# Adapter loads moved to the GpSimd queue, rank-factor rows repacked through DRAM, and the first batch's rank products postponed on TensorE

A Trainium2 kernel in raw Bass, reviewed for correctness before it was run.

## The reference

~~~python
import numpy as np
import jax
import jax.numpy as jnp
def _softmax(x, axis=-1):
    return jax.nn.softmax(x, axis=axis)
def _gelu(x):
    return jax.nn.gelu(x, approximate=True)
def _silu(x):
    return jax.nn.silu(x)
def _sigmoid(x):
    return jax.nn.sigmoid(x)
def _layernorm(x, axis=-1, eps=1e-05):
    m = jnp.mean(x, axis=axis, keepdims=True)
    v = jnp.var(x, axis=axis, keepdims=True)
    return (x - m) / jnp.sqrt(v + eps)
def _scatter_add(tgt, idx, src, axis=0):
    return tgt.at[idx].add(src)
def _segment_sum(src, seg, n):
    return jax.ops.segment_sum(src, seg, n)
kernel_name = 'mk_cond_resid_d2_seqx_r4_6747dd'
def setup_inputs(seed: int=0):
    np.random.seed(seed)
    _w = jnp.asarray
    def _rec_inputs():
        import jax
        import jax.numpy as jnp
        _rk = jax.random.key(seed)
        x = -0.000125 + 0.9999 * jax.random.normal(jax.random.fold_in(_rk, 1), (8, 256, 1024), jnp.float32)
        _lenS = 256 - jax.random.randint(jax.random.fold_in(_rk, 7), (8,), 0, max(1, 256 // 4) + 1, jnp.int32)
        _lenS2 = 256 - jax.random.randint(jax.random.fold_in(_rk, 8), (8,), 0, max(1, 256 // 4) + 1, jnp.int32)
        itok_B_0_23 = jax.random.randint(jax.random.fold_in(_rk, 11), (8,), 0, 24, jnp.int32)
        itok_B_6_15 = jax.random.randint(jax.random.fold_in(_rk, 12), (8,), 6, 16, jnp.int32)
        return (x, itok_B_0_23, itok_B_6_15)
    x, itok_B_0_23, itok_B_6_15 = _rec_inputs()
    def _L0_cond_setup():
        import jax, jax.numpy as jnp
        import numpy as np
        R = 16
        ALPHA = 32
        SCALING = ALPHA / R
        SLOTS = 32
        IN_F = 1024
        OUT_F = 1024
        B, T = (8, 256)
        key = jax.random.key(seed)
        k1, k2, k3, k4, k5, k6 = jax.random.split(key, 6)
        x = jax.random.normal(k1, (B, T, IN_F), dtype=jnp.float32)
        adapter_mapping = jax.random.randint(k2, (B,), 0, SLOTS, dtype=jnp.int32)
        W = jax.random.normal(k3, (OUT_F, IN_F), dtype=jnp.float32) * 0.02
        b = jax.random.normal(k4, (OUT_F,), dtype=jnp.float32) * 0.02
        lora_As = jax.random.normal(k5, (SLOTS, IN_F, R), dtype=jnp.float32) * 0.02
        lora_Bs = jax.random.normal(k6, (SLOTS, R, OUT_F), dtype=jnp.float32) * 0.02
        return {'x': x, 'adapter_mapping': adapter_mapping, 'W': W, 'b': b, 'lora_As': lora_As, 'lora_Bs': lora_Bs}
    _L0_cond_all = _L0_cond_setup()
    _L0_cond_in = {k: v for k, v in _L0_cond_all.items() if k in ('W', 'b', 'lora_As', 'lora_Bs')}
    del _L0_cond_all
    def _L1_cond_setup():
        import jax, jax.numpy as jnp
        import numpy as np
        B, S, D_IN, D_OUT = (4, 512, 1024, 1024)
        RANK, MAX_LORAS = (16, 32)
        key = jax.random.key(seed)
        ks = jax.random.split(key, 6)
        x = jax.random.normal(ks[0], (B, S, D_IN), dtype=jnp.float32)
        adapter_ids = jax.random.randint(ks[1], (B,), 0, MAX_LORAS)
        base_weight = jax.random.normal(ks[2], (D_OUT, D_IN), dtype=jnp.float32) * D_IN ** (-0.5)
        base_bias = jax.random.normal(ks[3], (D_OUT,), dtype=jnp.float32) * 0.01
        lora_A_w = jax.random.normal(ks[4], (MAX_LORAS, RANK, D_IN), dtype=jnp.float32) * D_IN ** (-0.5)
        lora_B_w = jax.random.normal(ks[5], (MAX_LORAS, D_OUT, RANK), dtype=jnp.float32) * RANK ** (-0.5)
        return {'x': x, 'adapter_ids': adapter_ids, 'base_weight': base_weight, 'base_bias': base_bias, 'lora_A_w': lora_A_w, 'lora_B_w': lora_B_w}
    _L1_cond_all = _L1_cond_setup()
    _L1_cond_in = {k: v for k, v in _L1_cond_all.items() if k in ('base_weight', 'base_bias', 'lora_A_w', 'lora_B_w')}
    del _L1_cond_all
    return {'x': x, 'itok_B_0_23': itok_B_0_23, 'itok_B_6_15': itok_B_6_15, 'L0_cond_W': _L0_cond_in['W'], 'L0_cond_b': _L0_cond_in['b'], 'L0_cond_lora_As': _L0_cond_in['lora_As'], 'L0_cond_lora_Bs': _L0_cond_in['lora_Bs'], 'L1_cond_base_weight': _L1_cond_in['base_weight'], 'L1_cond_base_bias': _L1_cond_in['base_bias'], 'L1_cond_lora_A_w': _L1_cond_in['lora_A_w'], 'L1_cond_lora_B_w': _L1_cond_in['lora_B_w']}
def reference(x, itok_B_0_23, itok_B_6_15, L0_cond_W, L0_cond_b, L0_cond_lora_As, L0_cond_lora_Bs, L1_cond_base_weight, L1_cond_base_bias, L1_cond_lora_A_w, L1_cond_lora_B_w):
    import jax
    import jax.numpy as jnp
    def _L0_cond_ref(x, adapter_mapping, W, b, lora_As, lora_Bs):
        import jax, jax.numpy as jnp
        import numpy as np
        R = 16
        ALPHA = 32
        SCALING = ALPHA / R
        SLOTS = 32
        IN_F = 1024
        OUT_F = 1024
        B, T = (8, 256)
        base_out = jnp.einsum('bti,oi->bto', x, W) + b
        A = lora_As[adapter_mapping]
        Bm = lora_Bs[adapter_mapping]
        lora_h = jnp.einsum('bti,bir->btr', x, A)
        lora_out = jnp.einsum('btr,bro->bto', lora_h, Bm)
        return base_out + lora_out * SCALING
    def _L1_cond_ref(x, adapter_ids, base_weight, base_bias, lora_A_w, lora_B_w):
        import jax, jax.numpy as jnp
        import numpy as np
        B, S, D_IN, D_OUT = (4, 512, 1024, 1024)
        RANK, MAX_LORAS = (16, 32)
        result = jnp.einsum('bsd,od->bso', x, base_weight) + base_bias
        A = lora_A_w[adapter_ids]
        Bw = lora_B_w[adapter_ids]
        h = jnp.einsum('bsd,brd->bsr', x, A)
        lora_out = jnp.einsum('bsr,bor->bso', h, Bw)
        result = result + lora_out
        return result.astype(x.dtype)
    x = x + _L0_cond_ref(x, itok_B_0_23, L0_cond_W, L0_cond_b, L0_cond_lora_As, L0_cond_lora_Bs)
    x = x + _L1_cond_ref(x, itok_B_6_15, L1_cond_base_weight, L1_cond_base_bias, L1_cond_lora_A_w, L1_cond_lora_B_w)
    return x
_drawn_inputs = setup_inputs
def setup_inputs(seed=0):
    import zlib
    import numpy as np
    out = dict(_drawn_inputs(seed))
    spreads = {}
    factors = {'L0_cond_b': 4.125, 'L1_cond_base_bias': 8.0}
    for name, (base, spread) in spreads.items():
        noise = np.random.default_rng([zlib.crc32(name.encode()), seed]).standard_normal(out[name].shape)
        drawn = base * np.exp(spread * noise) if base else spread * noise
        out[name] = jnp.asarray(drawn.astype(out[name].dtype))
    for name, factor in factors.items():
        out[name] = (out[name] * factor).astype(out[name].dtype)
    return out
~~~

## The kernel before

This version passed the check below.

~~~python
from contextlib import ExitStack
import concourse.bass as bass
from concourse import mybir
F32 = mybir.dt.float32
F32R = mybir.dt.float32r
I32 = mybir.dt.int32
ALU = mybir.AluOpType
ACT = mybir.ActivationFunctionType
P = 128
HALF = 512
STAGE_SLOTS = 3
BANKS_D = 6
FIRST_M = 3
DMA = 16
def lora_pair(nc, xT, W0, W1T, A0, B0T, A1T, B1, b0, b1, idx0, idx1, out):
    B, _, KT, T = xT.shape
    D = KT * P
    NH = D // HALF
    RK = A0.shape[-1]
    SLOTS = A0.shape[0]
    BR = B * RK
    assert BR == P and NH == 2 and T == 2 * P and B % 2 == 0
    QT = T // P
    STACK = 6 * RK + 2
    AUX_ST = FIRST_M
    with ExitStack() as ctx:
        def sb(name, shape, dt):
            return ctx.enter_context(nc.sbuf_tensor(name, shape, dt))
        def sem(name):
            return ctx.enter_context(nc.semaphore(name))
        w0_hi = sb("w0_hi", [P, KT, D], F32R)
        w0_lo = sb("w0_lo", [P, KT, D], F32R)
        w1 = sb("w1", [P, 2 * KT * D], F32R)
        w1_hi = w1[:, 0:KT * D].rearrange("p (k n) -> p k n", k=KT)
        w1_lo = w1[:, KT * D:2 * KT * D].rearrange("p (k n) -> p k n", k=KT)
        stage = sb("stage", [P, STAGE_SLOTS, 2 * D], F32)
        a1 = sb("a1", [P, KT, 2 * BR], F32R)
        b0w = sb("b0w", [P, KT, 2 * BR + 2], F32R)
        g_all = sb("g_all", [P, KT, BR], F32)
        AA_W = KT * 4 * RK + 4 * RK
        aa = sb("aa", [P, 2, AA_W], F32R)
        a0_raw = sb("a0_raw", [P, 2, KT * RK], F32)
        x_first = sb("x_first", [P, 2, KT * T], F32R)
        rows = sb("rows", [P, 4, HALF], F32)
        bias_sum = rows[:, 0:2, :].rearrange("p a n -> p (a n)")
        b1_raw = rows[:, 2:4, :].rearrange("p a n -> p (a n)")
        scratch = sb("scratch", [P, 2 * BR + 2], F32)
        s_t = sb("s_t", [P, BR], F32)
        h_sum = sb("h_sum", [2 * RK, T], F32)
        t_blk = sb("t_blk", [P, B], F32)
        ident = sb("ident", [P, P], F32)
        same_batch = sb("same_batch", [P, B, RK], F32)
        ones_b = sb("ones_b", [P, B], F32)
        b0_raw = sb("b0_raw", [P, KT], F32)
        t_sum = sb("t_sum", [P, 1], F32)
        idx = sb("idx", [1, 2 * B], I32)
        rb = w1[0:STACK, 0:B * D].rearrange("p (b n) -> p b n", b=B)
        at = B * D
        x_second = w1[:, at:at + 2 * KT * T].rearrange("p (s n) -> p s n", s=2)
        at += 2 * KT * T
        h_stack = [w1[:, at + s * T:at + (s + 1) * T] for s in range(2)]
        at += 2 * T
        c_hl = w1[0:B, at:at + 2 * D].rearrange("p (s n) -> p s n", s=2)
        at += 2 * D
        assert at <= 2 * KT * D
        x_hi = [v[:, 0, :].rearrange("p (k t) -> p k t", k=KT) for v in (x_first, x_second)]
        x_lo = [v[:, 1, :].rearrange("p (k t) -> p k t", k=KT) for v in (x_first, x_second)]
        r_hl = a1[:, :, :].rearrange("p k n -> p (k n)").rearrange("p (s n) -> p s n", s=2)
        b1_hl = b0w[:, :, :].rearrange("p k n -> p (k n)")[:, 0:2 * D].rearrange("p (s n) -> p s n", s=2)
        banks = [ctx.enter_context(nc.psum_tensor(f"bank{i}", [P, HALF], F32)) for i in range(8)]
        h_tmp = scratch[0:32, 0:T]
        w0_landed = [sem(f"w0_landed{s}") for s in range(STAGE_SLOTS)]
        w1_landed = [sem(f"w1_landed{s}") for s in range(STAGE_SLOTS)]
        lora_landed = sem("lora_landed")
        b1_landed = sem("b1_landed")
        idx_landed = sem("idx_landed")
        b0_landed = sem("b0_landed")
        bias1_landed = sem("bias1_landed")
        x_landed = [sem(f"x_landed{s}") for s in range(2)]
        a0_landed = [sem(f"a0_landed{s}") for s in range(2)]
        rb_landed = sem("rb_landed")
        stored = [sem(f"stored{s}") for s in range(4)]
        ident_made = sem("ident_made")
        masks_made = sem("masks_made")
        bias_zeroed = sem("bias_zeroed")
        diag_added = sem("diag_added")
        hi_made = sem("hi_made")
        lo_made = sem("lo_made")
        lora_hi = sem("lora_hi")
        lora_lo = sem("lora_lo")
        d_summed = sem("d_summed")
        d_hi = sem("d_hi")
        d_lo = sem("d_lo")
        aux_summed = sem("aux_summed")
        aux_copied = sem("aux_copied")
        aux_done = sem("aux_done")
        bias_step = sem("bias_step")
        st_step = sem("st_step")
        r_summed = sem("r_summed")
        c_summed = sem("c_summed")
        rc_hi = sem("rc_hi")
        b1_hi_made = sem("b1_hi_made")
        rc_lo = sem("rc_lo")
        ones_set = sem("ones_set")
        pad_set = sem("pad_set")
        aa_hi = sem("aa_hi")
        aa_ready = sem("aa_ready")
        x_hi_made = sem("x_hi_made")
        x_ready = sem("x_ready")
        h_summed = sem("h_summed")
        h_moved = sem("h_moved")
        h_added = sem("h_added")
        h_hi = sem("h_hi")
        h_ready = sem("h_ready")
        out_summed = sem("out_summed")
        out_copied = sem("out_copied")
        block = ctx.enter_context(nc.Block())
        items = [("w", k) for k in range(6)] + [("lora", 0)] + [("w", k) for k in range(6, KT)]
        LORA_ITEM = 6
        weights_to = [sum(kind == "w" for kind, _ in items[:i + 1]) for i in range(len(items))]
        slot_uses = [sum(kind == "w" and j % STAGE_SLOTS == i % STAGE_SLOTS
                         for j, (kind, _) in enumerate(items[:i + 1])) for i in range(len(items))]
        def stage_w(i, which):
            return stage[:, i % STAGE_SLOTS, which * D:(which + 1) * D]
        def stage_lora(which):
            return stage_w(LORA_ITEM, which).rearrange("p (k n) -> p k n", k=KT)
        def stage_consumed(eng, i):
            if items[i][0] == "w":
                eng.wait_ge(lo_made, 2 * weights_to[i])
            else:
                eng.wait_ge(lora_lo, 3)
        @block.sync
        def _(sp):
            def load_w(i, k):
                s = i % STAGE_SLOTS
                if i >= STAGE_SLOTS:
                    stage_consumed(sp, i - STAGE_SLOTS)
                sp.dma_start(stage_w(i, 0), W0[k * P:(k + 1) * P, :]).then_inc(w0_landed[s], DMA)
                sp.dma_start(stage_w(i, 1), W1T[k * P:(k + 1) * P, :]).then_inc(w1_landed[s], DMA)
            def load_x(s, b):
                sp.dma_start(stage[:, s, :], xT[bass.ds(b, 1), :, :, :].rearrange("b p k t -> p (b k t)")
                             ).then_inc(x_landed[s], DMA)
            def load_a0(s, b, free=None):
                slot = sp.value_load(idx[0:1, bass.ds(b, 1)], min_val=0, max_val=SLOTS - 1)
                if free is not None:
                    sp.wait_ge(aa_ready, free)
                sp.dma_start(a0_raw[:, s, :], A0[bass.ds(slot, 1), :, :, :].rearrange("s p k r -> p (s k r)")
                             ).then_inc(a0_landed[s], DMA)
            for i in range(LORA_ITEM):
                load_w(i, items[i][1])
                if i == 0:
                    sp.dma_start(idx[0:1, 0:B], idx0).then_inc(idx_landed, DMA)
                    sp.dma_start(idx[0:1, B:2 * B], idx1).then_inc(idx_landed, DMA)
                    sp.dma_start(b0_raw[:, :], b0).then_inc(b0_landed, DMA)
            sp.wait_ge(idx_landed, 2 * DMA)
            stage_consumed(sp, LORA_ITEM - STAGE_SLOTS)
            with sp.Fori(0, B) as b:
                i0 = sp.value_load(idx[0:1, bass.ds(b, 1)], min_val=0, max_val=SLOTS - 1)
                i1 = sp.value_load(idx[0:1, bass.ds(b + B, 1)], min_val=0, max_val=SLOTS - 1)
                sp.dma_start(stage_w(LORA_ITEM, 0)[:, bass.ds(b * BR, BR)],
                             A1T[bass.ds(i1, 1), :, :, :].rearrange("s p k r -> p (s k r)")).then_inc(lora_landed, DMA)
                sp.dma_start(stage_w(LORA_ITEM, 1)[:, bass.ds(b * BR, BR)],
                             B0T[bass.ds(i0, 1), :, :, :].rearrange("s p k r -> p (s k r)")).then_inc(lora_landed, DMA)
            for i in range(LORA_ITEM + 1, len(items)):
                load_w(i, items[i][1])
            for b in range(B):
                i1 = sp.value_load(idx[0:1, B + b:B + b + 1], min_val=0, max_val=SLOTS - 1)
                sp.dma_start(b1_raw[b * RK:(b + 1) * RK, :],
                             B1[bass.ds(i1, 1), :, :].rearrange("s r n -> (s r) n")).then_inc(b1_landed, DMA)
            sp.wait_ge(bias_zeroed, 1)
            sp.dma_start(bias_sum[0:1, :], b1).then_inc(bias1_landed, DMA)
            stage_consumed(sp, LORA_ITEM)
            load_x(0, 0)
            load_a0(0, 0)
            stage_consumed(sp, LORA_ITEM + 1)
            load_x(1, 1)
            load_a0(1, 1)
            def words(v):
                return v.bitcast(F32)
            sp.wait_ge(rc_lo, 3 * NH)
            for b in range(B):
                for g, part in enumerate((0, 1, 0)):
                    for j, src in enumerate((r_hl, b1_hl)):
                        r0 = (2 * g + j) * RK
                        sp.dma_start(words(rb[r0:r0 + RK, b, :]), words(src[b * RK:(b + 1) * RK, part, :])).then_inc(rb_landed, DMA)
            for part in range(2):
                sp.dma_start(words(rb[6 * RK + part:6 * RK + part + 1, :, :]), words(c_hl[:, part, :])).then_inc(rb_landed, DMA)
            with sp.Fori(1, B // 2) as i:
                for s in range(2):
                    sp.wait_ge(x_ready, i * 2 + (s - 1))
                    load_x(s, i * 2 + s)
                    load_a0(s, i * 2 + s, i * 2 + (s - 1))
        RB_DMAS = 6 * B + 2
        @block.gpsimd
        def _(pool):
            nc.gpsimd.memset(ident[:, :], 0.0).then_inc(ident_made, 1)
            pool.wait_ge(ident_made, 1)
            nc.gpsimd.affine_select(out=ident[:, :], in_=ident[:, :], compare_op=ALU.not_equal, fill=1.0, base=0,
                                    pattern=[[-1, P]], channel_multiplier=1).then_inc(ident_made, 1)
            nc.gpsimd.memset(ones_b[:, :], 1.0)
            nc.gpsimd.memset(same_batch[:, :, :], 1.0).then_inc(masks_made, 1)
            pool.wait_ge(masks_made, 1)
            nc.gpsimd.affine_select(out=same_batch[:, :, :], in_=same_batch[:, :, :], compare_op=ALU.is_ge, fill=0.0,
                                    base=0, pattern=[[-RK, B], [0, RK]], channel_multiplier=1).then_inc(masks_made, 1)
            pool.wait_ge(masks_made, 2)
            nc.gpsimd.affine_select(out=same_batch[:, :, :], in_=same_batch[:, :, :], compare_op=ALU.is_ge, fill=0.0,
                                    base=RK - 1, pattern=[[RK, B], [0, RK]], channel_multiplier=-1
                                    ).then_inc(masks_made, 1)
        @block.scalar
        def _(act):
            def high_w(i):
                k, n, s = items[i][1], weights_to[i], i % STAGE_SLOTS
                act.wait_ge(diag_added, 2 * n - 1)
                nc.scalar.copy(w0_hi[:, :, k * P:(k + 1) * P],
                               stage_w(i, 0).rearrange("p (m c) -> p m c", m=KT)).then_inc(hi_made, 1)
                act.wait_ge(diag_added, 2 * n)
                nc.scalar.copy(w1_hi[:, k, :], stage_w(i, 1)).then_inc(hi_made, 1)
            def high_lora():
                act.wait_ge(lora_landed, 2 * B * DMA)
                for which, to in ((0, a1), (1, b0w)):
                    nc.scalar.copy(to[:, :, 0:BR].rearrange("p k (b r) -> p b k r", b=B),
                                   stage_w(LORA_ITEM, which).rearrange("p (b k r) -> p b k r", b=B, k=KT)
                                   ).then_inc(lora_hi, 1)
                act.wait_ge(b0_landed, DMA)
                nc.scalar.copy(b0w[:, :, 2 * BR], b0_raw[:, :]).then_inc(lora_hi, 1)
            def aux_copy(j):
                act.wait_ge(aux_summed, j + 1)
                if j >= 1:
                    act.wait_ge(aux_done, j)
                n = 2 * BR + 2 if j == AUX_ST else BR
                nc.scalar.copy(scratch[:, 0:n], banks[6 + j % 2][:, 0:n]).then_inc(aux_copied, 1)
            def high_d(m):
                if m >= FIRST_M:
                    act.wait_ge(d_summed, NH * (m - FIRST_M + 1))
                for h in range(NH):
                    nc.scalar.copy(w0_hi[:, m, h * HALF:(h + 1) * HALF], banks[(NH * m + h) % BANKS_D][:, :]
                                   ).then_inc(d_hi, 1)
            for i in range(len(items)):
                if items[i][0] == "w":
                    high_w(i)
                else:
                    high_lora()
            for m in range(FIRST_M):
                aux_copy(m)
                high_d(m)
            aux_copy(AUX_ST)
            for m in range(FIRST_M, KT):
                aux_copy(m + 1)
                high_d(m)
            for h in range(NH):
                act.wait_ge(r_summed, h + 1)
                nc.scalar.mul(r_hl[:, 0, h * HALF:(h + 1) * HALF], banks[(NH * KT + h) % BANKS_D][:, :], 2.0
                              ).then_inc(rc_hi, 1)
            act.wait_ge(b1_landed, B * DMA)
            for h in range(NH):
                nc.scalar.copy(b1_hl[:, 0, h * HALF:(h + 1) * HALF], b1_raw[:, h * HALF:(h + 1) * HALF]
                               ).then_inc(rc_hi, 1)
            for h in range(NH):
                act.wait_ge(c_summed, h + 1)
                nc.scalar.copy(c_hl[:, 0, h * HALF:(h + 1) * HALF],
                               banks[(NH * (KT + 1) + h) % BANKS_D][0:B, :]).then_inc(rc_hi, 1)
            act.wait_ge(rc_lo, 3 * NH)
            def put(i, n, first):
                per = 2 * QT * NH
                act.wait_ge(out_summed, i * per + n + 1)
                if not first or n >= 4:
                    act.wait_ge(stored[n % 4], (i * (per // 4) + n // 4) * DMA)
                nc.scalar.copy(rows[:, n % 4, :], banks[(n + 2) % 4][:, :]).then_inc(out_copied, 1)
                act.wait_ge(out_copied, i * per + n + 1)
                t, h = n // NH, n % NH
                act.dma_start(out[bass.ds(i * (2 * T) + t * P, P), h * HALF:(h + 1) * HALF], rows[:, n % 4, :]
                              ).then_inc(stored[n % 4], DMA)
            for n in range(2 * QT * NH):
                put(0, n, True)
            with act.Fori(1, B // 2) as i:
                for n in range(2 * QT * NH):
                    put(i, n, False)
            for s in range(4):
                act.wait_ge(stored[s], B * QT * NH // 4 * DMA)
        @block.vector
        def _(dve):
            def low_w(i):
                k, n, s = items[i][1], weights_to[i], i % STAGE_SLOTS
                for which, landed in ((0, w0_landed), (1, w1_landed)):
                    dve.wait_ge(landed[s], slot_uses[i] * DMA)
                    if i == 0 and which == 0:
                        dve.wait_ge(ident_made, 2)
                    block_k = stage_w(i, which)[:, k * P:(k + 1) * P]
                    nc.vector.tensor_tensor(block_k, block_k, ident[:, :], ALU.add).then_inc(diag_added, 1)
                dve.wait_ge(hi_made, 2 * n - 1)
                nc.vector.tensor_tensor(w0_lo[:, :, k * P:(k + 1) * P],
                                        stage_w(i, 0).rearrange("p (m c) -> p m c", m=KT),
                                        w0_hi[:, :, k * P:(k + 1) * P], ALU.subtract).then_inc(lo_made, 1)
                dve.wait_ge(hi_made, 2 * n)
                nc.vector.tensor_tensor(w1_lo[:, k, :], stage_w(i, 1), w1_hi[:, k, :], ALU.subtract
                                        ).then_inc(lo_made, 1)
            def low_lora():
                for n, (which, to) in enumerate(((0, a1), (1, b0w))):
                    dve.wait_ge(lora_hi, n + 1)
                    nc.vector.tensor_tensor(to[:, :, BR:2 * BR].rearrange("p k (b r) -> p b k r", b=B),
                                            stage_w(LORA_ITEM, which).rearrange("p (b k r) -> p b k r", b=B, k=KT),
                                            to[:, :, 0:BR].rearrange("p k (b r) -> p b k r", b=B),
                                            ALU.subtract).then_inc(lora_lo, 1)
                dve.wait_ge(lora_hi, 3)
                nc.vector.tensor_tensor(b0w[:, :, 2 * BR + 1], b0_raw[:, :], b0w[:, :, 2 * BR],
                                        ALU.subtract).then_inc(lora_lo, 1)
            def g_add(m, j):
                dve.wait_ge(aux_copied, j + 1)
                nc.vector.tensor_tensor(g_all[:, m, :], banks[6 + j % 2][:, BR:2 * BR], scratch[:, 0:BR],
                                        ALU.add).then_inc(aux_done, 1)
            def low_d(m):
                for h in range(NH):
                    dve.wait_ge(d_hi, NH * m + h + 1)
                    cols = slice(h * HALF, (h + 1) * HALF)
                    nc.vector.tensor_tensor(w0_lo[:, m, cols], banks[(NH * m + h) % BANKS_D][:, :],
                                            w0_hi[:, m, cols], ALU.subtract).then_inc(d_lo, 1)
            def bias_add(k):
                for n, part in enumerate((w1_hi, w1_lo)):
                    if 2 * k + n == 0:
                        dve.wait_ge(bias1_landed, DMA)
                    else:
                        dve.wait_ge(bias_step, 2 * k + n)
                    nc.vector.scalar_tensor_tensor(out=bias_sum, in0=part[:, k, :], scalar=b0_raw[:, k:k + 1],
                                                   in1=bias_sum, op0=ALU.mult, op1=ALU.add).then_inc(bias_step, 1)
            def split_x(i, s, first=False):
                b = i * 2 + s
                dve.wait_ge(x_landed[s], (i + 1) * DMA)
                if not first:
                    dve.wait_ge(out_summed, (b - 1) * (QT * NH))
                raw = stage[:, s, :].rearrange("p (k t) -> p k t", k=KT)
                nc.vector.tensor_copy(x_hi[s], raw).then_inc(x_hi_made, 1)
                dve.wait_ge(x_hi_made, b + 1)
                nc.vector.tensor_tensor(x_lo[s], raw, x_hi[s], ALU.subtract).then_inc(x_ready, 1)
            def factors(i, s, first=False):
                b = i * 2 + s
                to = aa[:, s, 0:KT * 4 * RK].rearrange("p (k c) -> p k c", k=KT)
                g = g_all[:, :, bass.ds(b * RK, RK)]
                a0 = a0_raw[:, s, :].rearrange("p (k r) -> p k r", k=KT)
                dve.wait_ge(a0_landed[s], (i + 1) * DMA)
                if not first:
                    dve.wait_ge(h_summed, b - 1)
                nc.vector.tensor_copy(to[:, :, 0:RK], a0).then_inc(aa_hi, 1)
                nc.vector.tensor_copy(to[:, :, RK:2 * RK], g).then_inc(aa_hi, 1)
                dve.wait_ge(aa_hi, b * 2 + 2)
                nc.vector.tensor_tensor(to[:, :, 3 * RK:4 * RK], g, to[:, :, RK:2 * RK], ALU.subtract)
                nc.vector.tensor_tensor(to[:, :, 2 * RK:3 * RK], a0, to[:, :, 0:RK], ALU.subtract).then_inc(aa_ready, 1)
            def stack_h(i, s):
                b = i * 2 + s
                bank = banks[6 + s]
                dve.wait_ge(h_summed, b + 1)
                nc.vector.tensor_copy(h_tmp, bank[2 * RK:4 * RK, 0:T]).then_inc(h_moved, 1)
                dve.wait_ge(h_moved, b + 1)
                nc.vector.tensor_tensor(h_sum[:, :], bank[0:2 * RK, 0:T], h_tmp, ALU.add).then_inc(h_added, 1)
                dve.wait_ge(h_added, b + 1)
                nc.vector.tensor_copy(h_stack[s][0:2 * RK, :], h_sum[:, :]).then_inc(h_hi, 1)
                nc.vector.tensor_copy(h_stack[s][2 * RK:4 * RK, :], h_sum[:, :]).then_inc(h_hi, 1)
                dve.wait_ge(h_hi, b * 2 + 2)
                nc.vector.tensor_tensor(h_stack[s][4 * RK:6 * RK, :], h_sum[:, :], h_stack[s][0:2 * RK, :],
                                        ALU.subtract).then_inc(h_ready, 1)
            nc.vector.memset(bias_sum, 0.0).then_inc(bias_zeroed, 1)
            for s in range(2):
                nc.vector.memset(aa[:, s, KT * 4 * RK:AA_W].bitcast(F32), 0.0).then_inc(pad_set, 1)
            for i in range(len(items)):
                if items[i][0] == "w":
                    low_w(i)
                else:
                    low_lora()
            for m in range(FIRST_M):
                g_add(m, m)
                low_d(m)
            dve.wait_ge(aux_copied, AUX_ST + 1)
            dve.wait_ge(masks_made, 3)
            nc.vector.tensor_tensor(s_t[:, :], scratch[:, 0:BR], scratch[:, BR:2 * BR], ALU.add).then_inc(st_step, 1)
            nc.vector.tensor_tensor(t_sum[:, :], scratch[:, 2 * BR:2 * BR + 1], scratch[:, 2 * BR + 1:2 * BR + 2],
                                    ALU.add).then_inc(aux_done, 1)
            dve.wait_ge(st_step, 1)
            nc.vector.tensor_tensor(s_t[:, :], s_t[:, :], same_batch[:, :, :].rearrange("p b r -> p (b r)"),
                                    ALU.mult).then_inc(st_step, 1)
            dve.wait_ge(aux_done, AUX_ST + 1)
            nc.vector.tensor_scalar(t_blk[:, :], same_batch[:, :, 0], t_sum[:, 0:1], None, ALU.mult
                                    ).then_inc(st_step, 1)
            for m in range(FIRST_M, KT):
                g_add(m, m + 1)
                if m < KT - 1:
                    for k in range(2 * (m - FIRST_M), 2 * (m - FIRST_M) + 2):
                        bias_add(k)
                else:
                    split_x(0, 0, True)
                    factors(0, 0, True)
                low_d(m)
            for h in range(NH):
                cols = slice(h * HALF, (h + 1) * HALF)
                dve.wait_ge(rc_hi, h + 1)
                nc.vector.scalar_tensor_tensor(out=r_hl[:, 1, cols], in0=banks[(NH * KT + h) % BANKS_D][:, :],
                                               scalar=2.0, in1=r_hl[:, 0, cols], op0=ALU.mult, op1=ALU.subtract
                                               ).then_inc(rc_lo, 1)
            for h in range(NH):
                cols = slice(h * HALF, (h + 1) * HALF)
                dve.wait_ge(rc_hi, NH + h + 1)
                nc.vector.tensor_tensor(b1_hl[:, 1, cols], b1_raw[:, cols], b1_hl[:, 0, cols], ALU.subtract
                                        ).then_inc(rc_lo, 1)
            for h in range(NH):
                cols = slice(h * HALF, (h + 1) * HALF)
                dve.wait_ge(rc_hi, 2 * NH + h + 1)
                nc.vector.tensor_tensor(c_hl[:, 1, cols], banks[(NH * (KT + 1) + h) % BANKS_D][0:B, :],
                                        c_hl[:, 0, cols], ALU.subtract).then_inc(rc_lo, 1)
            for s in range(2):
                nc.vector.memset(h_stack[s][6 * RK:6 * RK + 2, :].bitcast(F32), 1.0).then_inc(ones_set, 1)
            stack_h(0, 0)
            split_x(0, 1, True)
            factors(0, 1, True)
            stack_h(0, 1)
            with dve.Fori(1, B // 2) as i:
                for s in range(2):
                    split_x(i, s)
                    factors(i, s)
                    stack_h(i, s)
        @block.tensor
        def _(pe):
            mm = nc.tensor.matmul
            def d_pass(m, h, k, left, right, start, stop):
                return mm(banks[(NH * m + h) % BANKS_D][:, :], left[:, m, k * P:(k + 1) * P],
                          right[:, k, h * HALF:(h + 1) * HALF], start=start, stop=stop)
            def aux(j, m):
                if j >= 2:
                    pe.wait_ge(aux_done, j - 1)
                for k in range(KT):
                    for n, left in enumerate((w0_hi, w0_lo)):
                        last = mm(banks[6 + j % 2][:, 0:2 * BR], left[:, m, k * P:(k + 1) * P], a1[:, k, :],
                                  start=(k == 0 and n == 0), stop=(k == KT - 1 and n == 1))
                last.then_inc(aux_summed, 1)
            for k in range(KT):
                pe.wait_ge(hi_made, 2 * k + 2)
                for m in range(FIRST_M):
                    for h in range(NH):
                        d_pass(m, h, k, w0_hi, w1_hi, k == 0, False)
                pe.wait_ge(lo_made, 2 * k + 2)
                for m in range(FIRST_M):
                    for h in range(NH):
                        d_pass(m, h, k, w0_hi, w1_lo, False, False)
                        d_pass(m, h, k, w0_lo, w1_hi, False, k == KT - 1)
            pe.wait_ge(lora_lo, 3)
            for m in range(FIRST_M):
                aux(m, m)
            pe.wait_ge(aux_done, AUX_ST - 1)
            for k in range(KT):
                for n in range(2):
                    last = mm(banks[6 + AUX_ST % 2][:, 0:2 * BR + 2], a1[:, k, n * BR:(n + 1) * BR], b0w[:, k, :],
                              start=(k == 0 and n == 0), stop=(k == KT - 1 and n == 1))
            last.then_inc(aux_summed, 1)
            for m in range(FIRST_M, KT):
                aux(m + 1, m)
                for h in range(NH):
                    pe.wait_ge(d_lo, NH * m + h + 1 - BANKS_D)
                    for k in range(KT):
                        d_pass(m, h, k, w0_hi, w1_hi, k == 0, False)
                        d_pass(m, h, k, w0_hi, w1_lo, False, False)
                        last = d_pass(m, h, k, w0_lo, w1_hi, False, k == KT - 1)
                    last.then_inc(d_summed, 1)
            pe.wait_ge(st_step, 3)
            pe.wait_ge(b1_landed, B * DMA)
            for h in range(NH):
                cols = slice(h * HALF, (h + 1) * HALF)
                bank = banks[(NH * KT + h) % BANKS_D]
                pe.wait_ge(d_lo, NH * KT + h + 1 - BANKS_D)
                mm(bank[:, :], s_t[:, :], b1_raw[:, cols], start=True, stop=False)
                for k in range(KT):
                    hi, lo = b0w[:, k, 0:BR], b0w[:, k, BR:2 * BR]
                    mm(bank[:, :], hi, w1_hi[:, k, cols], start=False, stop=False)
                    mm(bank[:, :], hi, w1_lo[:, k, cols], start=False, stop=False)
                    last = mm(bank[:, :], lo, w1_hi[:, k, cols], start=False, stop=(k == KT - 1))
                last.then_inc(r_summed, 1)
            pe.wait_ge(bias_step, 2 * KT)
            for h in range(NH):
                cols = slice(h * HALF, (h + 1) * HALF)
                bank = banks[(NH * (KT + 1) + h) % BANKS_D]
                pe.wait_ge(d_lo, NH * (KT + 1) + h + 1 - BANKS_D)
                mm(bank[0:B, :], ones_b[:, :], bias_sum[:, cols], start=True, stop=False)
                mm(bank[0:B, :], t_blk[:, :], b1_raw[:, cols], start=False, stop=True).then_inc(c_summed, 1)
            def batch(i, s, first):
                b = i * 2 + s
                pe.wait_ge(x_ready, b + 1)
                pe.wait_ge(aa_ready, b + 1)
                if not first:
                    pe.wait_ge(h_added, b - 1)
                for k in range(KT):
                    for n, part in enumerate((x_hi[s], x_lo[s])):
                        last = mm(banks[6 + s][:, 0:T], aa[:, s, k * 4 * RK:k * 4 * RK + P], part[:, k, :],
                                  start=(k == 0 and n == 0), stop=(k == KT - 1 and n == 1))
                last.then_inc(h_summed, 1)
                for q in range(QT):
                    tok = slice(q * P, (q + 1) * P)
                    for h in range(NH):
                        n = (s * QT + q) * NH + h
                        cols = slice(h * HALF, (h + 1) * HALF)
                        bank = banks[(n + 2) % 4][:, :]
                        if not (first and n < 4):
                            pe.wait_ge(out_copied, i * (2 * QT * NH) + (n - 3))
                        for k in range(KT):
                            mm(bank, x_hi[s][:, k, tok], w0_hi[:, k, cols], start=(k == 0), stop=False)
                            mm(bank, x_hi[s][:, k, tok], w0_lo[:, k, cols], start=False, stop=False)
                            mm(bank, x_lo[s][:, k, tok], w0_hi[:, k, cols], start=False, stop=False)
                        if q == 0 and h == 0:
                            pe.wait_ge(h_ready, b + 1)
                            if first and s == 0:
                                pe.wait_ge(rb_landed, RB_DMAS * DMA)
                                pe.wait_ge(ones_set, 2)
                        mm(bank, h_stack[s][0:STACK, tok], w1[0:STACK, bass.ds(b * D + h * HALF, HALF)], start=False, stop=True
                           ).then_inc(out_summed, 1)
            pe.wait_ge(d_lo, NH * KT)
            pe.wait_ge(pad_set, 2)
            for s in range(2):
                batch(0, s, True)
            with pe.Fori(1, B // 2) as i:
                for s in range(2):
                    batch(i, s, False)
def kernel(x, itok_B_0_23, itok_B_6_15, L0_cond_W, L0_cond_b, L0_cond_lora_As, L0_cond_lora_Bs,
           L1_cond_base_weight, L1_cond_base_bias, L1_cond_lora_A_w, L1_cond_lora_B_w):
    import numpy as np
    import concourse.bacc as bacc
    from concourse.bass_utils import run_bass_kernel_spmd
    x = np.asarray(x)
    B, T, D = x.shape
    kt = D // P
    def by_partition(a, axis):
        a = np.asarray(a)
        a = np.moveaxis(a, axis, 1)
        a = a.reshape(a.shape[0], kt, P, *a.shape[2:])
        return np.moveaxis(a, 2, 1)
    ins = {
        "xT": by_partition(x, 2),
        "W0": np.asarray(L0_cond_W),
        "W1T": np.asarray(L1_cond_base_weight).T,
        "A0": by_partition(L0_cond_lora_As, 1),
        "B0T": by_partition(L0_cond_lora_Bs, 2),
        "A1T": by_partition(L1_cond_lora_A_w, 2),
        "B1": np.asarray(L1_cond_lora_B_w).transpose(0, 2, 1),
        "b0": np.asarray(L0_cond_b).reshape(kt, P).T,
        "b1": np.asarray(L1_cond_base_bias).reshape(1, D),
        "idx0": np.asarray(itok_B_0_23).reshape(1, B),
        "idx1": np.asarray(itok_B_6_15).reshape(1, B),
    }
    nc = bacc.Bacc("TRN2", target_bir_lowering=False, num_devices=1)
    arrays, args = {}, []
    for name, a in ins.items():
        a = np.ascontiguousarray(a)
        arrays[name] = a
        args.append(nc.dram_tensor(name, a.shape, mybir.dt.from_np(a.dtype), kind="ExternalInput").ap())
    out = nc.dram_tensor("out", (B * T, D), F32, kind="ExternalOutput").ap()
    lora_pair(nc, *args, out)
    r = run_bass_kernel_spmd(nc, [arrays], core_ids=[0])
    return r.results[0]["out"].reshape(B, T, D)
~~~

## The change

The change shortens the path between the combined-weight phase and the first output batch. Adapter loads move to the GpSimd queue and land in buffers that are still idle (`g_all` and `b1_raw`), so the weight stream on the sync queue runs straight through its three stage slots. The 48 small SBUF-to-SBUF copies that built `rb` become two stores to internal DRAM tensors and six strided loads. TensorE runs the four dense products of batch 0 first and adds their rank products afterwards, so the `rb` repack overlaps matmul work.

~~~diff
--- before.py
+++ after.py
@@ -52,8 +52,10 @@
         same_batch = sb("same_batch", [P, B, RK], F32)
         ones_b = sb("ones_b", [P, B], F32)
         b0_raw = sb("b0_raw", [P, KT], F32)
         t_sum = sb("t_sum", [P, 1], F32)
+        r_dram = nc.dram_tensor("r_rows", (BR, 2, D), F32, kind="Internal").ap()
+        b1_dram = nc.dram_tensor("b1_rows", (BR, 2, D), F32, kind="Internal").ap()
         idx = sb("idx", [1, 2 * B], I32)
         rb = w1[0:STACK, 0:B * D].rearrange("p (b n) -> p b n", b=B)
         at = B * D
         x_second = w1[:, at:at + 2 * KT * T].rearrange("p (s n) -> p s n", s=2)
@@ -77,8 +79,9 @@
         b0_landed = sem("b0_landed")
         bias1_landed = sem("bias1_landed")
         x_landed = [sem(f"x_landed{s}") for s in range(2)]
         a0_landed = [sem(f"a0_landed{s}") for s in range(2)]
+        bounced = [sem("r_bounced"), sem("b1_bounced")]
         rb_landed = sem("rb_landed")
         stored = [sem(f"stored{s}") for s in range(4)]
         ident_made = sem("ident_made")
         masks_made = sem("masks_made")
@@ -114,84 +117,56 @@
         h_ready = sem("h_ready")
         out_summed = sem("out_summed")
         out_copied = sem("out_copied")
         block = ctx.enter_context(nc.Block())
-        items = [("w", k) for k in range(6)] + [("lora", 0)] + [("w", k) for k in range(6, KT)]
-        LORA_ITEM = 6
-        weights_to = [sum(kind == "w" for kind, _ in items[:i + 1]) for i in range(len(items))]
-        slot_uses = [sum(kind == "w" and j % STAGE_SLOTS == i % STAGE_SLOTS
-                         for j, (kind, _) in enumerate(items[:i + 1])) for i in range(len(items))]
-        def stage_w(i, which):
-            return stage[:, i % STAGE_SLOTS, which * D:(which + 1) * D]
-        def stage_lora(which):
-            return stage_w(LORA_ITEM, which).rearrange("p (k n) -> p k n", k=KT)
-        def stage_consumed(eng, i):
-            if items[i][0] == "w":
-                eng.wait_ge(lo_made, 2 * weights_to[i])
-            else:
-                eng.wait_ge(lora_lo, 3)
+        LORA_AFTER = 3
+        a1_raw = g_all[:, :, :].rearrange("p k n -> p (k n)")
+        b0t_raw = b1_raw
+        def slot_uses(k):
+            return k // STAGE_SLOTS + 1
+        def stage_w(k, which):
+            return stage[:, k % STAGE_SLOTS, which * D:(which + 1) * D]
+        def words(v):
+            return v.bitcast(F32)
         @block.sync
         def _(sp):
-            def load_w(i, k):
-                s = i % STAGE_SLOTS
-                if i >= STAGE_SLOTS:
-                    stage_consumed(sp, i - STAGE_SLOTS)
-                sp.dma_start(stage_w(i, 0), W0[k * P:(k + 1) * P, :]).then_inc(w0_landed[s], DMA)
-                sp.dma_start(stage_w(i, 1), W1T[k * P:(k + 1) * P, :]).then_inc(w1_landed[s], DMA)
             def load_x(s, b):
                 sp.dma_start(stage[:, s, :], xT[bass.ds(b, 1), :, :, :].rearrange("b p k t -> p (b k t)")
                              ).then_inc(x_landed[s], DMA)
-            def load_a0(s, b, free=None):
-                slot = sp.value_load(idx[0:1, bass.ds(b, 1)], min_val=0, max_val=SLOTS - 1)
-                if free is not None:
-                    sp.wait_ge(aa_ready, free)
-                sp.dma_start(a0_raw[:, s, :], A0[bass.ds(slot, 1), :, :, :].rearrange("s p k r -> p (s k r)")
-                             ).then_inc(a0_landed[s], DMA)
-            for i in range(LORA_ITEM):
-                load_w(i, items[i][1])
-                if i == 0:
+            for k in range(KT):
+                s = k % STAGE_SLOTS
+                if k >= STAGE_SLOTS:
+                    sp.wait_ge(lo_made, 2 * (k - STAGE_SLOTS + 1))
+                sp.dma_start(stage_w(k, 0), W0[k * P:(k + 1) * P, :]).then_inc(w0_landed[s], DMA)
+                sp.dma_start(stage_w(k, 1), W1T[k * P:(k + 1) * P, :]).then_inc(w1_landed[s], DMA)
+                if k == 0:
                     sp.dma_start(idx[0:1, 0:B], idx0).then_inc(idx_landed, DMA)
                     sp.dma_start(idx[0:1, B:2 * B], idx1).then_inc(idx_landed, DMA)
                     sp.dma_start(b0_raw[:, :], b0).then_inc(b0_landed, DMA)
-            sp.wait_ge(idx_landed, 2 * DMA)
-            stage_consumed(sp, LORA_ITEM - STAGE_SLOTS)
-            with sp.Fori(0, B) as b:
-                i0 = sp.value_load(idx[0:1, bass.ds(b, 1)], min_val=0, max_val=SLOTS - 1)
-                i1 = sp.value_load(idx[0:1, bass.ds(b + B, 1)], min_val=0, max_val=SLOTS - 1)
-                sp.dma_start(stage_w(LORA_ITEM, 0)[:, bass.ds(b * BR, BR)],
-                             A1T[bass.ds(i1, 1), :, :, :].rearrange("s p k r -> p (s k r)")).then_inc(lora_landed, DMA)
-                sp.dma_start(stage_w(LORA_ITEM, 1)[:, bass.ds(b * BR, BR)],
-                             B0T[bass.ds(i0, 1), :, :, :].rearrange("s p k r -> p (s k r)")).then_inc(lora_landed, DMA)
-            for i in range(LORA_ITEM + 1, len(items)):
-                load_w(i, items[i][1])
-            for b in range(B):
-                i1 = sp.value_load(idx[0:1, B + b:B + b + 1], min_val=0, max_val=SLOTS - 1)
-                sp.dma_start(b1_raw[b * RK:(b + 1) * RK, :],
-                             B1[bass.ds(i1, 1), :, :].rearrange("s r n -> (s r) n")).then_inc(b1_landed, DMA)
             sp.wait_ge(bias_zeroed, 1)
             sp.dma_start(bias_sum[0:1, :], b1).then_inc(bias1_landed, DMA)
-            stage_consumed(sp, LORA_ITEM)
-            load_x(0, 0)
-            load_a0(0, 0)
-            stage_consumed(sp, LORA_ITEM + 1)
-            load_x(1, 1)
-            load_a0(1, 1)
-            def words(v):
-                return v.bitcast(F32)
+            for s in range(2):
+                last_tile = (KT - 1) // STAGE_SLOTS * STAGE_SLOTS + s
+                sp.wait_ge(lo_made, 2 * (last_tile + 1))
+                load_x(s, s)
+            for n, (src, via) in enumerate(((r_hl, r_dram), (b1_hl, b1_dram))):
+                sp.wait_ge(rc_lo, NH * (n + 1))
+                sp.dma_start(via, words(src)).then_inc(bounced[n], DMA)
             sp.wait_ge(rc_lo, 3 * NH)
-            for b in range(B):
+            for part in range(2):
+                sp.dma_start(words(rb[6 * RK + part:6 * RK + part + 1, :, :]), words(c_hl[:, part, :])
+                             ).then_inc(rb_landed, DMA)
+            for n, via in enumerate((r_dram, b1_dram)):
+                sp.wait_ge(bounced[n], DMA)
                 for g, part in enumerate((0, 1, 0)):
-                    for j, src in enumerate((r_hl, b1_hl)):
-                        r0 = (2 * g + j) * RK
-                        sp.dma_start(words(rb[r0:r0 + RK, b, :]), words(src[b * RK:(b + 1) * RK, part, :])).then_inc(rb_landed, DMA)
-            for part in range(2):
-                sp.dma_start(words(rb[6 * RK + part:6 * RK + part + 1, :, :]), words(c_hl[:, part, :])).then_inc(rb_landed, DMA)
+                    r0 = (2 * g + n) * RK
+                    sp.dma_start(words(rb[r0:r0 + RK, :, :]), via[:, part, :].rearrange("(b r) n -> r b n", b=B)
+                                 ).then_inc(rb_landed, DMA)
             with sp.Fori(1, B // 2) as i:
                 for s in range(2):
                     sp.wait_ge(x_ready, i * 2 + (s - 1))
                     load_x(s, i * 2 + s)
-                    load_a0(s, i * 2 + s, i * 2 + (s - 1))
-        RB_DMAS = 6 * B + 2
+        RB_DMAS = 6 + 2
         @block.gpsimd
         def _(pool):
             nc.gpsimd.memset(ident[:, :], 0.0).then_inc(ident_made, 1)
             pool.wait_ge(ident_made, 1)
@@ -205,23 +180,46 @@
             pool.wait_ge(masks_made, 2)
             nc.gpsimd.affine_select(out=same_batch[:, :, :], in_=same_batch[:, :, :], compare_op=ALU.is_ge, fill=0.0,
                                     base=RK - 1, pattern=[[RK, B], [0, RK]], channel_multiplier=-1
                                     ).then_inc(masks_made, 1)
+            def adapter(b):
+                return pool.value_load(idx[0:1, bass.ds(b, 1)], min_val=0, max_val=SLOTS - 1)
+            pool.wait_ge(idx_landed, 2 * DMA)
+            with pool.Fori(0, B) as b:
+                i0, i1 = adapter(b), adapter(b + B)
+                pool.dma_start(a1_raw[:, bass.ds(b * BR, BR)],
+                               A1T[bass.ds(i1, 1), :, :, :].rearrange("s p k r -> p (s k r)")).then_inc(lora_landed, DMA)
+                pool.dma_start(b0t_raw[:, bass.ds(b * BR, BR)],
+                               B0T[bass.ds(i0, 1), :, :, :].rearrange("s p k r -> p (s k r)")).then_inc(lora_landed, DMA)
+            def load_a0(s, b, free=None):
+                i0 = adapter(b)
+                if free is not None:
+                    pool.wait_ge(aa_ready, free)
+                pool.dma_start(a0_raw[:, s, :], A0[bass.ds(i0, 1), :, :, :].rearrange("s p k r -> p (s k r)")
+                               ).then_inc(a0_landed[s], DMA)
+            for s in range(2):
+                load_a0(s, s)
+            pool.wait_ge(lora_lo, 3)
+            for b in range(B):
+                i1 = adapter(B + b)
+                pool.dma_start(b1_raw[b * RK:(b + 1) * RK, :],
+                               B1[bass.ds(i1, 1), :, :].rearrange("s r n -> (s r) n")).then_inc(b1_landed, DMA)
+            with pool.Fori(1, B // 2) as i:
+                for s in range(2):
+                    load_a0(s, i * 2 + s, i * 2 + (s - 1))
         @block.scalar
         def _(act):
-            def high_w(i):
-                k, n, s = items[i][1], weights_to[i], i % STAGE_SLOTS
-                act.wait_ge(diag_added, 2 * n - 1)
+            def high_w(k):
+                act.wait_ge(diag_added, 2 * k + 1)
                 nc.scalar.copy(w0_hi[:, :, k * P:(k + 1) * P],
-                               stage_w(i, 0).rearrange("p (m c) -> p m c", m=KT)).then_inc(hi_made, 1)
-                act.wait_ge(diag_added, 2 * n)
-                nc.scalar.copy(w1_hi[:, k, :], stage_w(i, 1)).then_inc(hi_made, 1)
+                               stage_w(k, 0).rearrange("p (m c) -> p m c", m=KT)).then_inc(hi_made, 1)
+                act.wait_ge(diag_added, 2 * k + 2)
+                nc.scalar.copy(w1_hi[:, k, :], stage_w(k, 1)).then_inc(hi_made, 1)
             def high_lora():
                 act.wait_ge(lora_landed, 2 * B * DMA)
-                for which, to in ((0, a1), (1, b0w)):
+                for raw, to in ((a1_raw, a1), (b0t_raw, b0w)):
                     nc.scalar.copy(to[:, :, 0:BR].rearrange("p k (b r) -> p b k r", b=B),
-                                   stage_w(LORA_ITEM, which).rearrange("p (b k r) -> p b k r", b=B, k=KT)
-                                   ).then_inc(lora_hi, 1)
+                                   raw.rearrange("p (b k r) -> p b k r", b=B, k=KT)).then_inc(lora_hi, 1)
                 act.wait_ge(b0_landed, DMA)
                 nc.scalar.copy(b0w[:, :, 2 * BR], b0_raw[:, :]).then_inc(lora_hi, 1)
             def aux_copy(j):
                 act.wait_ge(aux_summed, j + 1)
@@ -234,12 +232,11 @@
                     act.wait_ge(d_summed, NH * (m - FIRST_M + 1))
                 for h in range(NH):
                     nc.scalar.copy(w0_hi[:, m, h * HALF:(h + 1) * HALF], banks[(NH * m + h) % BANKS_D][:, :]
                                    ).then_inc(d_hi, 1)
-            for i in range(len(items)):
-                if items[i][0] == "w":
-                    high_w(i)
-                else:
+            for k in range(KT):
+                high_w(k)
+                if k == LORA_AFTER:
                     high_lora()
             for m in range(FIRST_M):
                 aux_copy(m)
                 high_d(m)
@@ -278,28 +275,27 @@
             for s in range(4):
                 act.wait_ge(stored[s], B * QT * NH // 4 * DMA)
         @block.vector
         def _(dve):
-            def low_w(i):
-                k, n, s = items[i][1], weights_to[i], i % STAGE_SLOTS
+            def low_w(k):
                 for which, landed in ((0, w0_landed), (1, w1_landed)):
-                    dve.wait_ge(landed[s], slot_uses[i] * DMA)
-                    if i == 0 and which == 0:
+                    dve.wait_ge(landed[k % STAGE_SLOTS], slot_uses(k) * DMA)
+                    if k == 0 and which == 0:
                         dve.wait_ge(ident_made, 2)
-                    block_k = stage_w(i, which)[:, k * P:(k + 1) * P]
+                    block_k = stage_w(k, which)[:, k * P:(k + 1) * P]
                     nc.vector.tensor_tensor(block_k, block_k, ident[:, :], ALU.add).then_inc(diag_added, 1)
-                dve.wait_ge(hi_made, 2 * n - 1)
+                dve.wait_ge(hi_made, 2 * k + 1)
                 nc.vector.tensor_tensor(w0_lo[:, :, k * P:(k + 1) * P],
-                                        stage_w(i, 0).rearrange("p (m c) -> p m c", m=KT),
+                                        stage_w(k, 0).rearrange("p (m c) -> p m c", m=KT),
                                         w0_hi[:, :, k * P:(k + 1) * P], ALU.subtract).then_inc(lo_made, 1)
-                dve.wait_ge(hi_made, 2 * n)
-                nc.vector.tensor_tensor(w1_lo[:, k, :], stage_w(i, 1), w1_hi[:, k, :], ALU.subtract
+                dve.wait_ge(hi_made, 2 * k + 2)
+                nc.vector.tensor_tensor(w1_lo[:, k, :], stage_w(k, 1), w1_hi[:, k, :], ALU.subtract
                                         ).then_inc(lo_made, 1)
             def low_lora():
-                for n, (which, to) in enumerate(((0, a1), (1, b0w))):
+                for n, (raw, to) in enumerate(((a1_raw, a1), (b0t_raw, b0w))):
                     dve.wait_ge(lora_hi, n + 1)
                     nc.vector.tensor_tensor(to[:, :, BR:2 * BR].rearrange("p k (b r) -> p b k r", b=B),
-                                            stage_w(LORA_ITEM, which).rearrange("p (b k r) -> p b k r", b=B, k=KT),
+                                            raw.rearrange("p (b k r) -> p b k r", b=B, k=KT),
                                             to[:, :, 0:BR].rearrange("p k (b r) -> p b k r", b=B),
                                             ALU.subtract).then_inc(lora_lo, 1)
                 dve.wait_ge(lora_hi, 3)
                 nc.vector.tensor_tensor(b0w[:, :, 2 * BR + 1], b0_raw[:, :], b0w[:, :, 2 * BR],
@@ -359,12 +355,11 @@
                                         ALU.subtract).then_inc(h_ready, 1)
             nc.vector.memset(bias_sum, 0.0).then_inc(bias_zeroed, 1)
             for s in range(2):
                 nc.vector.memset(aa[:, s, KT * 4 * RK:AA_W].bitcast(F32), 0.0).then_inc(pad_set, 1)
-            for i in range(len(items)):
-                if items[i][0] == "w":
-                    low_w(i)
-                else:
+            for k in range(KT):
+                low_w(k)
+                if k == LORA_AFTER:
                     low_lora()
             for m in range(FIRST_M):
                 g_add(m, m)
                 low_d(m)
@@ -487,27 +482,32 @@
                     for n, part in enumerate((x_hi[s], x_lo[s])):
                         last = mm(banks[6 + s][:, 0:T], aa[:, s, k * 4 * RK:k * 4 * RK + P], part[:, k, :],
                                   start=(k == 0 and n == 0), stop=(k == KT - 1 and n == 1))
                 last.then_inc(h_summed, 1)
-                for q in range(QT):
-                    tok = slice(q * P, (q + 1) * P)
-                    for h in range(NH):
-                        n = (s * QT + q) * NH + h
-                        cols = slice(h * HALF, (h + 1) * HALF)
-                        bank = banks[(n + 2) % 4][:, :]
-                        if not (first and n < 4):
-                            pe.wait_ge(out_copied, i * (2 * QT * NH) + (n - 3))
-                        for k in range(KT):
-                            mm(bank, x_hi[s][:, k, tok], w0_hi[:, k, cols], start=(k == 0), stop=False)
-                            mm(bank, x_hi[s][:, k, tok], w0_lo[:, k, cols], start=False, stop=False)
-                            mm(bank, x_lo[s][:, k, tok], w0_hi[:, k, cols], start=False, stop=False)
-                        if q == 0 and h == 0:
-                            pe.wait_ge(h_ready, b + 1)
-                            if first and s == 0:
-                                pe.wait_ge(rb_landed, RB_DMAS * DMA)
-                                pe.wait_ge(ones_set, 2)
-                        mm(bank, h_stack[s][0:STACK, tok], w1[0:STACK, bass.ds(b * D + h * HALF, HALF)], start=False, stop=True
-                           ).then_inc(out_summed, 1)
+                defer = first and s == 0
+                def rank_product(n):
+                    q, h = n // NH % QT, n % NH
+                    if n % (QT * NH) == 0:
+                        pe.wait_ge(h_ready, b + 1)
+                    mm(banks[(n + 2) % 4][:, :], h_stack[s][0:STACK, q * P:(q + 1) * P],
+                       w1[0:STACK, bass.ds(b * D + h * HALF, HALF)], start=False, stop=True).then_inc(out_summed, 1)
+                for n in range(s * QT * NH, (s + 1) * QT * NH):
+                    q, h = n // NH % QT, n % NH
+                    tok, cols = slice(q * P, (q + 1) * P), slice(h * HALF, (h + 1) * HALF)
+                    bank = banks[(n + 2) % 4][:, :]
+                    if not (first and n < 4):
+                        pe.wait_ge(out_copied, i * (2 * QT * NH) + (n - 3))
+                    for k in range(KT):
+                        mm(bank, x_hi[s][:, k, tok], w0_hi[:, k, cols], start=(k == 0), stop=False)
+                        mm(bank, x_hi[s][:, k, tok], w0_lo[:, k, cols], start=False, stop=False)
+                        mm(bank, x_lo[s][:, k, tok], w0_hi[:, k, cols], start=False, stop=False)
+                    if not defer:
+                        rank_product(n)
+                if defer:
+                    pe.wait_ge(rb_landed, RB_DMAS * DMA)
+                    pe.wait_ge(ones_set, 2)
+                    for n in range(QT * NH):
+                        rank_product(n)
             pe.wait_ge(d_lo, NH * KT)
             pe.wait_ge(pad_set, 2)
             for s in range(2):
                 batch(0, s, True)
~~~

## The check

The check is the build for the chip, then a run in the instruction-level simulator with its race detector on. The run must end, and the outputs must be finite and agree with the reference within bounds. The ways it can end:

A. it passes
B. a data race: two accesses to the same memory (SBUF, PSUM or DRAM) that nothing orders, a PSUM bank conflict among them
C. a semaphore race: a wait that different increments can meet, or an increment or clear that is not ordered with a wait and can change what the wait sees
D. deadlock or hang: instructions wait on each other for ever, whether the build finds the cycle, the simulator stops, or the run times out
E. NaN or inf turns up in an output or on the way
F. wrong values: finite, but they differ from the reference by more than the check allows
G. a read of memory that was never written or still holds another tile's data, or an access out of bounds
H. the build refuses the kernel: no space, an operand or instruction that the hardware rules do not allow, or a check of the builder such as low-precision accumulation
I. the chip stops the program with an error

## The review, before the run

Sizes: B=8, KT=8, NH=2, QT=2, RK=16, STACK=98, BANKS_D=6.

**Weight stream.** Tile k uses slot k%3 and waits `lo_made` >= 2(k-2), so tile k-3 is finished. DVE subtracts only after `hi_made`, so ScalarE's read is covered too. `load_x(0)` waits for 14 (tile 6, slot 0) and `load_x(1)` for 16 (tile 7, slot 1). Safe.

**Adapter staging.** `lora_landed` gets 16 DMAs of 16, which is 256 and equals `2 * B * DMA`. `g_all` is rewritten by `g_add`, which is behind `aux_summed`, which is behind PE's `wait_ge(lora_lo, 3)`. `b1_raw` is refilled only after Pool's `wait_ge(lora_lo, 3)`. DVE's `lora_hi` waits put ScalarE's reads before that. Safe.

**A0 loads on Pool.** Batch b waits `aa_ready` >= b-1, so batch b-2 has released the slot. The `a0_landed[s]` waits at (i+1)*16 match one load per trip. Safe.

**DRAM bounce.** The stores wait `rc_lo` >= 2 and >= 4. The loads wait the full `bounced[n]` count, which the Trainium skill's DMA page names as the needed ordering. `"(b r) n -> r b n"` with r0 = (2g+n)*16 reproduces the old layout. Six loads plus two c rows make 8 DMAs, equal to `RB_DMAS`. Every word of both DRAM tensors is written. `rb` overwrites `w1` only after `rc_lo` >= 6, which follows PE's R pass and all of `bias_add`. Safe.

**Space and progress.** SBUF is unchanged at about 205 KiB per partition. The deferred products need `rb_landed` and `h_ready`. Neither depends on `out_summed`, so there is no cycle.

**PSUM banks in the first batch.** This place deserves the least trust. The dense products use `banks[(n + 2) % 4]`: n=0 to 3 use banks 2, 3, 0, 1. Their previous users were:
- Banks 2 and 3: the D pass for m=7 (14%6 and 15%6), released by `pe.wait_ge(d_lo, NH * KT)`.
- Banks 0 and 1: the c product, `banks[(NH * (KT + 1) + h) % BANKS_D]`, 18%6=0 and 19%6=1. ScalarE reads them for `c_hl[:, 0, ...]` (`rc_hi` 5 and 6), and DVE reads them again for `c_hl[:, 1, ...]` (`rc_lo` 5 and 6).

The old code ran n=0's rank product before touching bank 0, and that product waited on `rb_landed` at its full count. The `rb` DMAs start after `rc_lo` >= 3*NH = 6, so that wait also proved banks 0 and 1 had been read. The `h_ready` wait gave the same proof, because `stack_h(0, 0)` follows the c subtractions on DVE.

With `defer` true, both waits come after all four dense products. Between c's last matmul and the `start=True` matmul of n=2, PE waits only for:
- `d_lo` >= 16, raised by `low_d(7)`, before DVE's r, b1 and c work.
- `pad_set` >= 2, raised at the very start.
- `x_ready` >= 1 and `aa_ready` >= 1, raised by `split_x(0, 0, True)` and `factors(0, 0, True)`, both before `low_d(7)`.

The `out_copied` wait is skipped by `not (first and n < 4)`, and the `h_added` wait by `not first`. Nothing orders ScalarE's and DVE's reads of partitions 0-7 of banks 0 and 1 before PE overwrites them for n=2 and n=3.

The 16 h matmuls and the 48 matmuls of n=0 and n=1 probably give the readers time in practice, so values might come out right. That is only timing, and a detector that follows semaphores will report the pair. The Trainium skill's PSUM page also requires a semaphore guard per bank and quadrant. A wait for `rc_lo` >= 3*NH before n=2 would close it.

**Numerics.** Each output bank still holds one group: `start` at k=0 and `stop` on the rank product. Four groups stay open in four different banks. Safe.

Chances: A 7%, B 86%, C 1%, D 1%, E 0.5%, F 1%, G 1%, H 2%, I 0.5%.

Forecast: B

## The result

The version failed with a data race.

~~~text
PsumBankConflict: PSUM bank conflict (core 0): PE WRITE(bank0) and the earlier Activation READ(bank0) both use PSUM bank 0, partitions 0-31, and nothing orders them: the earlier instruction is Activation instruction #49 and engine PE is only synchronized with Activation instructions through #44. Two engines may not access one 2048-byte PSUM bank within the same 32-partition quadrant at the same time, reads included and whether or not their bytes overlap (here partitions 0-7 on Activation and 0-127 on PE): the bank is one single-ported RAM per partition and the hardware does not arbitrate. On trn2 the NEFF runs to completion and NRT reports TRAINIUM_NC_ERROR_TYPE_PSUM_COLLISION (NRT_EXEC_COMPLETED_WITH_ERR, code 1004), a colliding read can return corrupted data and a colliding Activation or DVE write is mostly dropped; measured for every pairing of a PE write, an Activation read or write and a DVE read or write in one block, clean across quadrants and across banks. Order the two with a semaphore wait, or put them on different banks. (neuron-cc's scheduler fences such pairs, in a pass concourse does not run; Tile serializes the accesses to each PSUM bank.)
Prior Instruction I-479 : ACT TensorCopy wait:S[c_summed]>=1 out=[dt.float32r@w1_set+12800:[[16384, 8], [1, 512]]] in=[dt.float32@bank0_set:[[512, 8], [1, 512]]]  update:S[rc_hi]++1
Current Instruction I-1630 :  PE Matmult out=[dt.float32@bank0_set:[[512, 128], [1, 512]]] in=[dt.float32r@w0_hi_set:[[8192, 128], [1, 512]], dt.float32r@x_first_set+128:[[4096, 128], [1, 128]]] start_tensor_calc=True stop_tensor_calc=False tile_size=(128, 128) tile_position=(0, 0) 
~~~

## The repair

A later version passed the same check. Against the failing version:

~~~diff
--- before.py
+++ after.py
@@ -496,6 +496,8 @@
                     bank = banks[(n + 2) % 4][:, :]
                     if not (first and n < 4):
                         pe.wait_ge(out_copied, i * (2 * QT * NH) + (n - 3))
+                    if first and n == 2:
+                        pe.wait_ge(rc_lo, 3 * NH)
                     for k in range(KT):
                         mm(bank, x_hi[s][:, k, tok], w0_hi[:, k, cols], start=(k == 0), stop=False)
                         mm(bank, x_hi[s][:, k, tok], w0_lo[:, k, cols], start=False, stop=False)
~~~

## Why

The fault is an ordering lost when the rank products moved. In the first batch, the dense product for n writes `banks[(n + 2) % 4]`, so n=2 writes bank 0 and n=3 writes bank 1. The last earlier users of these banks are the two halves of the c row. TensorE sums them in `banks[(NH * (KT + 1) + h) % BANKS_D]`, which is 18%6=0 and 19%6=1. ScalarE then reads each for `c_hl[:, 0, ...]`, and VectorE reads each again for `c_hl[:, 1, ...]`.

In the version before, the rank product of n=0 came straight after the dense product of n=0. It was preceded by `pe.wait_ge(h_ready, b + 1)` and `pe.wait_ge(rb_landed, RB_DMAS * DMA)`. The `rb` copies start only after `sp.wait_ge(rc_lo, 3 * NH)`, and VectorE reaches `rc_lo` = 6 only after both c subtractions. So the wait for `rb` also proved that banks 0 and 1 had been read before n=2, as did the wait for `h_ready`, which VectorE raises after those subtractions. Nothing in the old code said so.

With `defer` true, both waits come after all four dense products. Between c's last matmul and n=2, TensorE now waits only for `d_lo` >= 16, `pad_set` >= 2, `x_ready` >= 1 and `aa_ready` >= 1. The `out_copied` wait is skipped because n < 4. `d_lo` = 16 is raised by the last `low_d`, before VectorE's r, b1 and c work, and of ScalarE's work it proves nothing past the 16 `high_d` copies.

The tool's numbers agree with a count of ScalarE's instructions, taken from 1. There are 16 in `high_w`, 3 in `high_lora`, 9 in `aux_copy` and 16 in `high_d`, which makes 44. That is "only synchronized with Activation instructions through #44". Two `mul` instructions for r and two copies for b1 follow, so #49 is the copy of the first half of c. Its output `w1_set+12800` is the offset of `c_hl`: 8192 + 4096 + 512.

The current instruction reads `x_first_set+128` and has `start_tensor_calc=True`. That is `x_hi[0]` at k=0 and q=1, writing bank 0, so it is the first matmul of n=2.

The repair adds `pe.wait_ge(rc_lo, 3 * NH)` under `if first and n == 2:`. `rc_lo` has exactly six increments, two each for r, b1 and c, all from VectorE in program order. The sixth waits for `rc_hi` >= 6, so it stands behind ScalarE's reads of both banks, and the fifth and sixth increments are VectorE's own reads. One wait before n=2 therefore covers bank 0 and, since TensorE issues in order, bank 1 for n=3.

This is a cure: the order is now real, not merely hidden from the detector. It adds no cycle, because everything `rc_lo` needs from TensorE is issued before the batches begin. n=0 and n=1 still need not wait for the `rb` repack.

The repaired version differs from the failing one in these two lines only, and it passed. So the Pool-queue loads, the DRAM bounce, the reuse of `g_all` and `b1_raw`, and the new weight loop have nothing to do with this failure.

The message names one pair only. By the code, VectorE's read of bank 0 and both reads of bank 1 were equally unordered, but no run reported them. The evidence also does not show whether the accesses overlapped in time, or whether any output value was wrong.

## On a chip

Yes, if the two accesses meet. The Trainium skill's "PSUM — Partial Sum Buffer" page measures a TensorE write against a ScalarE or VectorE read in one bank and quadrant as a `PSUM_COLLISION` (status 1004) with corrupted reads, and by the code a matmul that came first would also overwrite the c sums, which enter every batch as a bias row. About 64 matmuls stand between the c sums and n=2, so the reads would probably finish first; nothing here was run on a chip.

## The review in hindsight

The review named the fault and its letter. The deciding step was to list, for each bank of the first batch, its previous user and then every wait TensorE still passes before reusing it: "Nothing orders ScalarE's and DVE's reads of partitions 0-7 of banks 0 and 1 before PE overwrites them for n=2 and n=3."

It also explained why the old code was safe. The `rb_landed` wait (by way of `rc_lo`) and the `h_ready` wait in front of n=0's rank product each carried the proof, and deferring the product moved both behind n=2 and n=3.

The wait it proposed, `rc_lo` >= 3*NH before n=2, is the one the repair adds. Its "Safe" verdicts on the other areas are consistent with the repaired version passing with those lines unchanged.

## What to carry to other kernels

When a change moves or postpones a wait, list everything that wait proved, not only the data it is named after. Here a wait for landed DMAs, and the wait for `h_ready` beside it, also proved that two PSUM banks had been read out. For each bank an accumulation opens with `start=True`, find its last readers on every engine and the semaphore that puts them before the write. A skipped first-trip wait such as `if not (first and n < 4)` is safe only if the setup phase's readers of that bank are fenced some other way.
